# A change to a kernel

A Trainium2 kernel in raw Bass. Each change is traced through the code before it is run; then its result is given, and at the end why.

## The inputs

From the reference program:

~~~python
kernel_name = 'mk_decoder_postln_d2_seqx_r8_3d9e60'
~~~

The reference program's inputs, by name, type and shape:

~~~text
x: float32 [4, 256, 256]
ctx_2048: float32 [4, 256, 256]
L0_attn_Wq: float32 [256, 2048]
L0_attn_Wk: float32 [256, 2048]
L0_attn_Wv: float32 [256, 2048]
L0_attn_Wo: float32 [2048, 256]
L0_xattn_decay: float32 [1, 16, 1]
L0_ffn_norm_w: float32 [256]
L0_ffn_gate_w: float32 [32, 256]
L0_ffn_w13: float32 [32, 256, 256]
L0_ffn_w2: float32 [32, 128, 256]
L0_ffn_shared_gate_w: float32 [256, 128]
L0_ffn_shared_up_w: float32 [256, 128]
L0_ffn_shared_down_w: float32 [128, 256]
L1_attn_w_q: float32 [256, 2048]
L1_attn_w_kv: float32 [256, 1024]
L1_attn_w_dense: float32 [2048, 256]
L1_xattn_Wi: float32 [768, 16]
L1_xattn_bi: float32 [16]
L1_xattn_Wf: float32 [768, 16]
L1_xattn_bf: float32 [16]
L1_xattn_ln_scale: float32 [256]
L1_ffn_gate_weight: float32 [64, 256]
L1_ffn_inv_mapping: int32 [8, 8]
L1_ffn_mask_up_W: float32 [8, 256, 8]
L1_ffn_gate_W: float32 [8, 176, 256]
L1_ffn_gate_qa: float32 [8, 8, 8, 256]
L1_ffn_gate_qb: float32 [8, 8, 176, 8]
L1_ffn_gate_scale: float32 [8, 176]
L1_ffn_up_W: float32 [8, 176, 256]
L1_ffn_up_qa: float32 [8, 8, 8, 256]
L1_ffn_up_qb: float32 [8, 8, 176, 8]
L1_ffn_up_scale: float32 [8, 176]
L1_ffn_down_W: float32 [8, 256, 176]
L1_ffn_down_qa: float32 [8, 8, 8, 176]
L1_ffn_down_qb: float32 [8, 8, 256, 8]
L1_ffn_down_scale: float32 [8, 256]
L1_ffn_sh_gate_W: float32 [352, 256]
L1_ffn_sh_up_W: float32 [352, 256]
L1_ffn_sh_down_W: float32 [256, 352]
~~~

## The kernel

This version passes the check below. Parts that the changes do not touch are left out, as marked.

~~~python
from contextlib import ExitStack
import concourse.bass as bass
from concourse import mybir
import numpy as np
P = 128
B, S, D = 4, 256, 256
T = B * S
NT = T // P
DC = D // P
QT = S // P
HALF = T // 2
H, HD = 16, 128
CAUSAL = P + S
LN_EPS = 1e-5
LAG = 3
# ... lines 16 to 22 left out
AX = mybir.AxisListType.X
def at_least(eng, sem, count):
    if isinstance(count, int) and count <= 0:
        return
    eng.wait_ge(sem, count)
class Shared:
    pass
class Memory:
    def __init__(self, nc, stack):
        self.nc, self.stack = nc, stack
        self.sems = []
    def sb(self, name, shape, dt=F32):
        return self.stack.enter_context(self.nc.sbuf_tensor(name, shape, dt))
    def ps(self, name, shape, dt=F32):
        return self.stack.enter_context(self.nc.psum_tensor(name, shape, dt))
    def sem(self, name):
        if not self.sems:
            self.stack.callback(self.clear)
        self.sems.append(self.nc.alloc_semaphore(name=name))
        return self.sems[-1]
    def clear(self):
        for sem in self.sems:
            self.nc.gpsimd.sem_clear(sem)
            self.nc.release_semaphore(sem)
def product(pe, out, left, right, start=True, stop=True):
    pe.matmul(out, left[0], right[1], start=start, stop=False)
    pe.matmul(out, left[0], right[0], start=False, stop=False)
    return pe.matmul(out, left[1], right[0], start=False, stop=stop)
class Parts:
    def __init__(self, m, name, shape):
        self.h, self.l = m.sb(f"{name}_h", shape, F32R), m.sb(f"{name}_l", shape, F32R)
# ... lines 54 to 61 stand in the diff
        self.ssq = m.sb(f"{tag}_ssq", [P, NT])
        self.var = m.sb(f"{tag}_var", [P, NT])
        self.rstd = m.sb(f"{tag}_rstd", [P, NT])
        self.summed = m.sem(f"{tag}_summed")
# ... lines 66 to 69 left out
        self.normed = m.sem(f"{tag}_normed")
        self.k = k
    def mean(self, dve, tile, base=0):
        dve.wait_ge(self.summed, base + tile + 1)
        dve.tensor_scalar(self.nmean[:, tile:tile + 1], self.sum[:, tile:tile + 1], -1.0 / D, None,
                          ALU.mult).then_inc(self.centred, 1)
    def squares(self, act, tile):
        act.wait_ge(self.centred, tile + 1)
        at_least(act, self.squared, tile - 1)
        act.activation(self.sq[:, tile % 2, :], self.t[:, tile, :], ACT.Square, bias=self.nmean[:, tile:tile + 1],
                       accum_out=self.ssq[:, tile:tile + 1]).then_inc(self.squared, 1)
    def power(self, pool, tile, eps=LN_EPS):
        pool.wait_ge(self.squared, tile + 1)
        pool.tensor_scalar(self.var[:, tile:tile + 1], self.ssq[:, tile:tile + 1], 1.0 / D, eps,
                           ALU.mult, ALU.add).then_inc(self.var_done, 1)
        pool.wait_ge(self.var_done, tile + 1)
        pool.tensor_tensor(self.rstd[:, tile:tile + 1], self.var[:, tile:tile + 1], self.k.minus_half[:, 0:1],
                           ALU.pow).then_inc(self.rstd_done, 1)
    def apply(self, dve, tile):
        dve.wait_ge(self.rstd_done, tile + 1)
        dve.tensor_scalar(self.k.x[:, tile, :], self.t[:, tile, :], self.nmean[:, tile:tile + 1],
                          self.rstd[:, tile:tile + 1], ALU.add, ALU.mult).then_inc(self.normed, 1)
class WideNormState(NormState):
    LEAST, UNIT, MOST = 1e-15, 2.0 ** -64, 1e9
    def __init__(self, m, k, tag):
# ... lines 95 to 105 left out
        self.step = m.sem(f"{tag}_step")
        self.steps = 0
    def mean(self, dve, tile, eps=LN_EPS):
        one = slice(tile, tile + 1)
# ... lines 110 to 117 left out
        dve.tensor_scalar(self.scaled[:, one], self.amax[:, one], self.LEAST, None, ALU.max).then_inc(self.peaked_, 1)
# ... lines 119 to 121 left out
        dve.reciprocal(self.inv[:, one], self.scaled[:, one]).then_inc(self.inverted, 1)
# ... lines 123 to 127 left out
    def squares(self, act, tile):
        act.wait_ge(self.inverted, tile + 1)
        at_least(act, self.squared, tile - 1)
        act.activation(self.sq[:, tile % 2, :], self.t[:, tile, :], ACT.Square, scale=self.inv[:, tile:tile + 1],
                       accum_out=self.ssq[:, tile:tile + 1]).then_inc(self.squared, 1)
    def power(self, pool, tile):
        one = slice(tile, tile + 1)
# ... lines 135 to 140 left out
        chain(pool.tensor_scalar(self.var[:, one], self.ssq[:, one], 1.0 / D, self.eps_part[:, one], ALU.mult, ALU.add))
        chain(pool.tensor_tensor(self.rstd[:, one], self.var[:, one], self.k.minus_half[:, 0:1], ALU.pow))
        chain(pool.tensor_scalar(self.ok[:, one], self.reach2[:, one], self.ssq[:, one], 1.0, ALU.mult, ALU.is_lt))
        chain(pool.tensor_tensor(self.factor[:, one], self.rstd[:, one], self.ok[:, one], ALU.mult))
        pool.tensor_tensor(self.scaled[:, one], self.factor[:, one], self.inv[:, one], ALU.mult
                           ).then_inc(self.rstd_done, 1)
    def apply(self, dve, tile):
        dve.wait_ge(self.rstd_done, tile + 1)
        dve.tensor_scalar(self.k.x[:, tile, :], self.t[:, tile, :], self.scaled[:, tile:tile + 1], None, ALU.mult
                          ).then_inc(self.normed, 1)
# ... lines 151 to 159 stand in the diff
        self.rtotal = m.sb(f"{tag}_rtotal", [P, self.PROBS, QT])
        self.probsT = m.sb(f"{tag}_probsT", [P, 2, CAUSAL])
        self.score_ps = m.ps(f"{tag}_score_ps", [P, 2, 512])
        self.turn_ps = m.ps(f"{tag}_turn_ps", [P, 2, 512])
        self.mix_ps = m.ps(f"{tag}_mix_ps", [P, 2, 512])
# ... lines 165 to 168 left out
        self.normed = m.sem(f"{tag}_normed")
        self.turned = m.sem(f"{tag}_turned")
# ... lines 171 to 173 left out
    def scores(self, pe, n, b, q, key):
# ... lines 175 to 182 left out
    def turn(self, pe, n, b):
        r = b % 2
        pe.wait_ge(self.normed, n + 1)
# ... lines 186 to 189 left out
        last.then_inc(self.turned, 1)
    def mix(self, pe, n, b, v):
# ... lines 192 to 197 left out
    def maxima(self, dve, n, b):
# ... lines 199 to 204 left out
    def exps(self, act, n, b):
# ... lines 206 to 208 left out
        act.activation(self.probs[:, b, 0:P], self.score_ps[:, r, 0:P], ACT.Exp, bias=self.nmax[:, b, 0:1],
                       accum_out=self.total[:, b, 0:1])
        act.activation(self.probs[:, b, P:P + S], self.score_ps[:, r, P:P + S], ACT.Exp, bias=self.nmax[:, b, 1:2],
                       accum_out=self.total[:, b, 1:2]).then_inc(self.exped, 1)
    def divide(self, dve, n, b):
# ... lines 214 to 217 left out
        dve.tensor_scalar(self.probs[:, b, P:P + S], self.probs[:, b, P:P + S], self.rtotal[:, b, 1:2], None,
                          ALU.mult).then_inc(self.normed, 1)
    def keep_turned(self, act, n, b):
        act.wait_ge(self.turned, n + 1)
        at_least(act, self.mixed, n - 1)
        act.activation(self.probsT[:, b % 2, :], self.turn_ps[:, b % 2, 0:CAUSAL], ACT.Copy).then_inc(self.turned_kept, 1)
    def mixed_out(self, b, head):
        return self.k.ctxT[:, bass.ds(head, 1), b * S:(b + 1) * S].rearrange("p a s -> p (a s)")
    def keep_mixed_act(self, act, n, b, head):
        act.wait_ge(self.mixed, n + 1)
        act.activation(self.mixed_out(b, head), self.mix_ps[:, b % 2, 0:S], ACT.Copy).then_inc(self.mixed_kept, 1)
    def keep_mixed(self, dve, n, b, head):
        dve.wait_ge(self.mixed, n + 1)
        dve.tensor_copy(self.mixed_out(b, head), self.mix_ps[:, b % 2, 0:S]).then_inc(self.mixed_kept, 1)
def layer0_attention(nc, k, I):
    with ExitStack() as stack:
        m = Memory(nc, stack)
        ROT = 4
        w = m.sb("a0_w", [P, 2, 3, DC, HD])
        w_p = Parts(m, "a0_w", [P, 2, 2, DC, HD])
        x_h, x_l = m.sb("a0_x_h", [P, DC, T], F32R), m.sb("a0_x_l", [P, DC, T], F32R)
        qk = m.sb("a0_qk", [P, 2, 2, T])
        v = m.sb("a0_v", [P, 2, NT, HD])
        by_cos = k.h[:, :, :].rearrange("p t d -> p (t d)").rearrange("p (r s) -> p r s", r=ROT)
# ... lines 242 to 248 stand in the diff
        w_in = [m.sem("a0_w_in0"), m.sem("a0_w_in1")]
        qk_proj = m.sem("a0_qk_proj")
        v_proj = m.sem("a0_v_proj")
        rot_in = m.sem("a0_rot_in")
# ... lines 253 to 260 left out
        def heads(eng, emit):
# ... lines 262 to 268 left out
        with nc.Block() as block:
            @block.sync
            def _(sp):
                def load(h, par):
                    at_least(sp, v_proj, 2 * (h - 2) + 2)
                    for n, name in enumerate(("L0_attn_Wq", "L0_attn_Wk", "L0_attn_Wv")):
                        sp.dma_start(w[:, par, n], I[name][:, bass.ds(h * HD, HD)].rearrange("(c p) d -> p c d", p=P)
                                     ).then_inc(w_in[par], 16)
# ... lines 277 to 283 left out
            def _(pe):
                def project(h, pair, par, c):
# ... lines 286 to 304 left out
                    else:
                        tokens = slice(half * HALF, (half + 1) * HALF)
# ... lines 307 to 310 left out
                def mix(h, par, b):
                    if b % 2 == 0:
                        pe.wait_ge(v_kept, 2 * h + b // 2 + 1)
                    at.mix(pe, 4 * h + b, b, lambda j: v[:, par, 2 * b + j, :])
# ... lines 315 to 395 left out
                def cut_low(h, par):
                    for piece in range(2):
                        pool.wait_ge(w_high, 2 * h + piece + 1)
                        pool.tensor_tensor(w_p.l[:, par, piece], w[:, par, piece], w_p.h[:, par, piece], ALU.subtract
                                           ).then_inc(w_low, 1)
# ... lines 401 to 405 left out
                def emit(h, pair, par, first, last, ahead):
                    if ahead:
                        cut_low(h + 2, par)
                    if not last:
                        for c in NQK:
                            rotate(h + 1, c, 1 - par)
# ... lines 412 to 419 left out
                def cut_high(h, pair, par):
                    act.wait_ge(w_in[par], 48 * (pair + 1))
                    at_least(act, v_proj, 2 * (h - 1))
                    for piece in range(2):
                        act.activation(w_p.h[:, par, piece], w[:, par, piece], ACT.Copy).then_inc(w_high, 1)
# ... lines 425 to 461 left out
E0, TOP0, CAP, I0 = 32, 4, 2 * T * 4 // 32, 128
SLOTS = E0 * CAP
# ... lines 464 to 469 left out
        turn_ps = m.ps("t0_turn_ps", [P, 2, 512])
# ... lines 471 to 496 left out
        step = m.sem("r_step")
# ... lines 498 to 744 left out
def layer0_experts(nc, k, I):
    RING = 4
    with ExitStack() as stack:
# ... lines 748 to 756 left out
        turn_ps = m.ps("e_turn_ps", [P, 2, 512])
# ... lines 758 to 760 left out
        w_in = [m.sem(f"e_w_in{r}") for r in range(RING)]
        w2_in = [m.sem(f"e_w2_in{r}") for r in range(RING)]
        w_high, w_low = m.sem("e_w_high"), m.sem("e_w_low")
        stored = k.stored
        turned = m.sem("e_turned")
# ... lines 766 to 771 left out
        with nc.Block() as block:
# ... lines 773 to 812 left out
            def _(pool):
                def cut_low(e, r):
                    pool.wait_ge(w_high, e + 1)
                    pool.tensor_tensor(w13_p.l[:, r], w13[:, r], w13_p.h[:, r], ALU.subtract).then_inc(w_low, 1)
                with pool.Fori(0, E0 // RING) as rnd:
                    for r in range(RING):
                        cut_low(RING * rnd + r, r)
# ... lines 820 to 828 left out
            def _(pe):
                def turn(e, r, rnd):
# ... lines 831 to 867 left out
            def _(act):
# ... lines 869 to 872 left out
                def cut_high(e, r, rnd):
                    act.wait_ge(w_in[r], 16 * (rnd + 1))
                    at_least(act, up_done, e - RING + 1)
                    act.activation(w13_p.h[:, r], w13[:, r], ACT.Copy).then_inc(w_high, 1)
# ... lines 877 to 891 left out
            def _(dve):
# ... lines 893 to 902 left out
                def emit(rnd, first, last):
                    for r in range(RING):
# ... lines 905 to 909 left out
                        dve.tensor_tensor(actT[:, r % 2, :], silu[:, r % 2, :], up_ps[:, r % 2, CAP:2 * CAP], ALU.mult
                                          ).then_inc(act_done, 1)
                        if not (first and r == 0):
# ... lines 913 to 987 stand in the diff
    @block.scalar
    def _(act):
        if act_first:
            act_first(act)
        for t in range(NT + LAG + 1):
            if t < NT:
                ln.squares(act, t)
            u = t - LAG - 1
            if u >= 0:
                act.wait_ge(turned, u + 1)
                act.activation(k.xT[:, :, u * P:(u + 1) * P],
                               turn_ps[:, u % 2, 0:D].rearrange("p (c s) -> p c s", c=DC), ACT.Copy
                               ).then_inc(k.xT_ready, 1)
# ... lines 1001 to 1005 left out
    def _(pe):
        if extra_pe:
            extra_pe(pe)
        for t in range(NT):
            pe.wait_ge(ln.normed, t + 1)
            if t >= 2:
                pe.wait_ge(k.xT_ready, base + t - 1)
            for c in range(DC):
                last = pe.transpose(turn_ps[:, t % 2, c * P:(c + 1) * P], k.x[:, t, c * P:(c + 1) * P], k.ident[:, :])
            last.then_inc(turned, 1)
            if pe_after and t:
                pe.wait_ge(k.xT_ready, base + t)
                pe_after(pe, t - 1)
        if pe_after:
            pe.wait_ge(k.xT_ready, base + NT)
            pe_after(pe, NT - 1)
GROUPS = 4
HPG = H // GROUPS
# ... lines 1024 to 1171 stand in the diff
        y_ps = m.ps("p1_y_ps", [P, 2, 512])
        turn_ps = m.ps("p1_turn_ps", [P, 2, 512])
        ln = NormState(m, k, "ln_d")
        projected = m.sem("p1_projected")
        c_high, c_low = m.sem("p1_c_high"), m.sem("p1_c_low")
        turned = m.sem("p1_turned")
        with nc.Block() as block:
            def project(pe):
                pe.wait_ge(k.wo1_in, 16)
                for t in range(NT):
                    at_least(pe, ln.summed, t - 1)
                    for h in range(H):
# ... lines 1184 to 1186 left out
            def high(act):
                act.wait_ge(k.spread_in, 16)
                act.activation(k.spread[:, :, :, :, :].rearrange("p a b c r -> p (a b c r)"), k.spread_w, ACT.Copy)
                act.wait_ge(k.ctx1_in, k.ctx1_loads)
                for c in range(DC):
                    act.activation(k.c_p.h[:, c, :], k.cT[:, c, :], ACT.Copy).then_inc(c_high, 1)
            @block.vector
            def _(dve):
# ... lines 1195 to 1198 left out
                for t in range(NT):
                    dve.wait_ge(projected, t + 1)
                    dve.scalar_tensor_tensor(ln.t[:, t, :], y_ps[:, t % 2, 0:D], 1.0, k.x[:, t, :], ALU.mult,
                                             ALU.add, accum_out=ln.sum[:, t:t + 1]).then_inc(ln.summed, 1)
# ... lines 1203 to 1208 left out
            def _(pool):
                for t in range(NT):
                    ln.power(pool, t)
            norm_tail(block, k, ln, turn_ps, turned, project, act_first=high)
LH, LW = 16, 16
# ... lines 1214 to 1216 left out
ROWS = P // B
def stack_of(k, n):
    of_x, c, half = n // (2 * STACKS), n // 2 % STACKS, n % 2
    return (k.x_stack if of_x else k.key_stack)[:, c, half * HALF:(half + 1) * HALF]
def layer1_gates(nc, k, I):
    with ExitStack() as stack:
        m = Memory(nc, stack)
        i_ps, f_ps = m.ps("g_i_ps", [P, 512]), m.ps("g_f_ps", [P, 512])
        turn_ps = m.ps("g_turn_ps", [P, 512])
# ... lines 1226 to 1229 left out
        parts = m.sb("g_parts", [P, 3, CAUSAL], BF16)
        x_p = Parts(m, "g_x", [P, DC, T])
# ... lines 1232 to 1234 left out
        x_high, x_low = m.sem("g_x_high"), m.sem("g_x_low")
        stacked, kept_a, kept_v = m.sem("g_stacked"), m.sem("g_kept_a"), m.sem("g_kept_v")
        gates = m.sem("g_gates")
        step = m.sem("g_step")
# ... lines 1239 to 1246 left out
        turned = m.sem("g_turned")
        kept = m.sem("g_kept")
        v_zero = m.sem("g_v_zero")
        with nc.Block() as block:
            @block.tensor
            def _(pe):
# ... lines 1253 to 1262 left out
                for n in range(4 * STACKS):
# ... lines 1264 to 1268 left out
                    tokens = slice(half * HALF, (half + 1) * HALF)
# ... lines 1270 to 1339 left out
            def _(pool):
                pool.memset(k.nM_rows[:, :, :], 0.0).then_inc(v_zero, 1)
# ... lines 1342 to 1353 left out
def layer1_lstm(nc, k, I):
    RING = 3
    DECS = 6
    GROUP = P // VW
# ... lines 1358 to 1360 left out
    with ExitStack() as stack:
        m = Memory(nc, stack)
        dec = m.sb("l_dec", [P, DECS, CAUSAL])
        C = k.wo1[:, 0:12, :].rearrange("p a d -> p (a d)").rearrange("p (r s) -> p r s", r=2 * GROUP)
# ... lines 1365 to 1368 left out
        norm, normed, rnorm = (m.sb(f"l_{n}", [P, QT, LH]) for n in ("norm", "normed", "rnorm"))
# ... lines 1370 to 1374 left out
        turn_ps = m.ps("l_turn_ps", [P, 512])
# ... lines 1376 to 1385 left out
        turned = m.sem("l_turned")
        raw_kept = m.sem("l_raw_kept")
        h_read = m.sem("l_h_read")
        step = m.sem("l_step")
        var_done = m.sem("l_var_done")
        rstd_done = m.sem("l_rstd_done")
        STEPS = 11
        AT_HEAD = {9: (0, 1, 2, 3), 10: (4,), 11: (5, 6), 12: (7,), 13: (8,), 14: (9,)}
        with nc.Block() as block:
# ... lines 1395 to 1404 left out
            def _(pe):
# ... lines 1406 to 1453 left out
                for n in range(LH * B):
                    exponents(n + RING - 1)
                    products(n + 2)
                    G = n // GROUP - 1
# ... lines 1458 to 1466 left out
            def _(act):
# ... lines 1468 to 1479 left out
                for n in range(LH * B):
# ... lines 1481 to 1489 left out
                    G = n // GROUP - 2
# ... lines 1491 to 1582 left out
        turn_ps = m.ps("n1_turn_ps", [P, 2, 512])
        ln = NormState(m, k, "ln_e")
        turned = m.sem("n1_turned")
# ... lines 1586 to 1597 left out
            def _(pool):
                for t in range(NT):
                    ln.power(pool, t)
# ... lines 1601 to 1603 left out
SIDE = E1 // 2
# ... lines 1605 to 1631 left out
        turn_ps = m.ps("s_turn_ps", [P, 512])
# ... lines 1633 to 1652 left out
        step = m.sem("s_step")
# ... lines 1654 to 1660 left out
            def _(sp):
                sp.dma_start(inv_i[:, :], I["inv_mapping"].to_broadcast([P, E1])).then_inc(loaded, 16)
                k.ew.load(sp, 0)
                k.ew.load(sp, 1)
# ... lines 1665 to 1841 left out
        self.I = I
# ... lines 1843 to 1857 left out
        self.w_in = [m.sem("m_w_in0"), m.sem("m_w_in1")]
        self.ones_in = m.sem("m_ones_in")
        self.scaled = m.sem("m_scaled")
        self.w_high = m.sem("m_w_high")
        self.w_low = m.sem("m_w_low")
# ... lines 1863 to 1870 left out
        r, I = e % 2, self.I
        at_least(sp, self.w_low, PIECES1 * (e - 1))
        for dst, name, pattern in ((self.mu_w[:, r, :], "mu1", "p f -> p f"),
                                   (self.rep_w[:, r, :], "rep1", "p f -> p f"),
                                   (self.up_w[:, r], "up1", "(c p) f -> p c f"),
                                   (self.lora_w[:, r, :], "lora1", "p f -> p f"),
                                   (self.down_w[:, r], "down1", "(c p) f -> p c f"),
                                   (self.dqa_w[:, r], "dqa1", "(c p) f -> p c f")):
# ... lines 1879 to 1902 left out
        part, whole = self.pieces(e, piece)
# ... lines 1904 to 1913 left out
        part, whole = self.pieces(e, piece)
# ... lines 1915 to 1920 left out
        w_low = ew.w_low
# ... lines 1922 to 1953 left out
            def _(sp):
                for e in range(2, F1):
                    ew.load(sp, e)
            @block.gpsimd
            def _(pool):
                pool.memset(act1[:, :], 0.0).then_inc(cleared, 1)
                for e in range(1, F1):
                    ew.scale(pool, e)
                    for piece in range(PIECES1):
                        ew.low(pool, e, piece)
# ... lines 1964 to 2099 left out
                def add(n, q):
                    t = n % 2 * 4 + q
                    dve.wait_ge(down_done, 2 * n + q // 2 + 1)
                    at_least(dve, added, 4 * (n - 2) + q + 1)
                    dve.scalar_tensor_tensor(k.y[:, t, :], down_ps[:, q // 2, q % 2 * D:(q % 2 + 1) * D], k.scalar[:, t, n // 2:n // 2 + 1],
                                             k.y[:, t, :], ALU.mult, ALU.add).then_inc(added, 1)
# ... lines 2106 to 2145 left out
        ln = NormState(m, k, "ln_f")
# ... lines 2147 to 2160 left out
            def _(act):
                for t in range(NT):
                    ln.squares(act, t)
            @block.gpsimd
            def _(pool):
                for t in range(NT):
                    ln.power(pool, t)
            @block.sync
            def _(sp):
                for t in range(NT):
                    sp.wait_ge(ln.normed, t + 1)
                    sp.dma_start(y_out[:, t, :], k.x[:, t, :]).then_inc(stored, 16)
                sp.wait_ge(stored, 16 * NT)
def layer1(nc, k, I, O):
    with ExitStack() as stack:
        k.ctxT = Memory(nc, stack).sb("attnT1", [P, H, T])
# ... lines 2177 to 2207 left out
        def _(sp):
            sp.dma_start(k.sel[:, :, :], I["sel"]).then_inc(k.sel_in, 16)
            sp.dma_start(k.after_bf[:, :], I["after_bf"]).then_inc(k.sel_in, 16)
# ... lines 2211 to 2217 left out
    k.kv_in, k.wo1_in, k.ctx1_in = m.sem("kv_in"), m.sem("wo1_in"), m.sem("ctx1_in")
# ... lines 2219 to 2226 left out
    spread = np.zeros((P, 2, 2, 4, P), np.float32)
    for row in range(P):
# ... lines 2229 to 2238 left out
    after = np.where(np.arange(P)[:, None] > np.arange(P)[None, :], -1e30, 0.0)
    return {"sel": sel, "rep1": rep, "after_bf": np.concatenate([after, after], 1).astype(mybir.dt.np(BF16)),
            "spread": spread.reshape(P, -1), "iota1": np.tile(np.arange(E1, dtype=np.float32), (P, 1)),
# ... lines 2242 to 2277 left out
def load_inputs(nc, k, I):
    k.x_loads = DC * 16
    first = [(k.cos_q, "cos_q"), (k.sin_q, "sin_q"), (k.cos_k, "cos_k"), (k.sin_k, "sin_k"),
# ... lines 2281 to 2284 left out
        def _(sp):
            for c in range(DC):
                sp.dma_start(k.xT[:, c, :], I["xT"][c * P:(c + 1) * P, :]).then_inc(k.x_loaded, 16)
        @block.scalar
        def _(act):
            for dst, name in first:
                act.dma_start(dst[:, :], I[name]).then_inc(k.first_in, 16)
        @block.vector
        def _(dve):
            dve.memset(k.minus_half[:, :], -0.5)
            dve.memset(k.zeros[:, :], 0.0).then_inc(k.zeros_ready, 1)
# ... lines 2296 to 2301 left out
    for dst, name in loads:
# ... lines 2303 to 2307 left out
def build(nc, I, O):
    with ExitStack() as stack:
# ... lines 2310 to 2312 left out
        k.xT = m.sb("xT", [P, DC, T])
        k.cT = m.sb("cT", [P, DC, T])
        k.ident = m.sb("ident", [P, P])
# ... lines 2316 to 2325 left out
        k.weight = m.sb("weight", [P, NT, TOP0])
        k.to_slot = m.sb("to_slot", [P, NT, TOP0], I32)
        k.from_slot = m.sb("from_slot", [P, NT, TOP0], I32)
        k.slots = nc.dram_tensor("slots", [SLOTS, D], F32, kind="Internal").ap()
        k.out_slots = nc.dram_tensor("out_slots", [SLOTS, D], F32, kind="Internal").ap()
# ... lines 2331 to 2334 left out
        k.xT_ready, k.hT_ready = m.sem("xT_ready"), m.sem("hT_ready")
# ... lines 2336 to 2338 left out
        k.xT_count = 0
        k.spread_in = m.sem("spread_in")
        k.y_stored = m.sem("y_stored")
        k.sh1_in = m.sem("sh1_in")
        k.fetched = [m.sem(f"c_fetched{t}") for t in range(NT)]
# ... lines 2344 to 2356 left out
        k.wo1 = m.sb("wo1", [P, H, D])
        k.w_kv, k.c_tok, k.wo = k.hT, k.h, k.wo1
        layer0_experts(nc, k, I)
        k.c_stack = stack.enter_context(ExitStack())
        mc = Memory(nc, k.c_stack)
        k.c_p = Parts(mc, "c_p", [P, DC, T])
        k.spread_w, k.spread = k.hT[:, :, :].rearrange("p c t -> p (c t)"), mc.sb("spread", [P, 2, 2, 4, P], F32R)
        k.kv_stack = stack.enter_context(ExitStack())
# ... lines 2365 to 2371 stand in the diff
    ang = np.outer(np.arange(S, dtype=np.float32), freqs)
    cos, sin = (np.repeat(f(ang).astype(np.float32).T, 2, 0) for f in (np.cos, np.sin))
    sin[0::2] *= -1.0
    scale = np.float32(1.0 / np.sqrt(HD))
    mask = np.tile(np.where(np.arange(P)[None, :] > np.arange(P)[:, None], -1e30, 0.0), (1, 2))
    return {"ident": np.eye(P, dtype=np.float32), "ident_bf": np.eye(P).astype(mybir.dt.np(BF16)),
            "mask_bf": mask.astype(mybir.dt.np(BF16)), "cos_q": cos * scale, "cos_k": cos, "sin_q": sin * scale,
# ... lines 2379 to 2402 left out
    arrays, I = {}, {}
# ... lines 2404 to 2406 left out
        I[name] = nc.dram_tensor(f"in_{name}_dram", v.shape, mybir.dt.from_np(v.dtype), kind="ExternalInput").ap()
# ... lines 2408 to 2413 left out
~~~

## The check

Each version is built for the chip and then run in the instruction-level simulator with its race detector on. The run must end, and the outputs must be finite and agree with the reference within bounds. A version can fail by a data race, a semaphore race, a deadlock, NaN or inf, wrong values, a read of memory that it has not written, or a refusal by the build. The simulator fills memory that was never written with NaN and refuses most reads of bytes that still belong to an earlier tile. The race detector takes semaphore waits and drains, with what follows from them, as order. Queue order serves between TensorE's matmuls and transposes, except in the row-tile case below; on another engine it does not order a compute instruction's write after an earlier compute instruction's read, whatever the distance. It also counts as data races, when nothing orders them, two engines on one PSUM bank and 32-partition quadrant, reads included; two matmuls from different row tiles of one tiling mode into one bank and quadrant; and two Pool instructions in which different Q7 cores both read or both write the same 16 partitions, the cores being counted from each operand's start partition. A wait on an engine's compute instruction covers its earlier compute instructions. Most reads of SBUF or PSUM bytes last written under another tensor's name are refused, padding included.

## Change 1, to the kernel above

~~~diff
--- before.py
+++ after.py
@@ -54,8 +54,8 @@
     def __getitem__(self, at):
         return self.h[at], self.l[at]
 class NormState:
-    def __init__(self, m, k, tag):
-        self.t = m.sb(f"{tag}_t", [P, NT, D])
+    def __init__(self, m, k, tag, t=None):
+        self.t = t if t is not None else m.sb(f"{tag}_t", [P, NT, D])
         self.sq = m.sb(f"{tag}_sq", [P, 2, D])
         self.sum = m.sb(f"{tag}_sum", [P, NT])
         self.nmean = m.sb(f"{tag}_nmean", [P, NT])
@@ -151,9 +151,9 @@
 class Attend:
     PROBS = 4
     TURN, MIX, KEEP = 2, 3, 4
-    def __init__(self, m, k, tag):
+    def __init__(self, m, k, tag, spare):
         self.k = k
-        spare = k.y[:, 0:6, :].rearrange("p t d -> p (t d)")
+        spare = spare[:, 0:6, :].rearrange("p t d -> p (t d)")
         self.probs = spare.rearrange("p (r s) -> p r s", r=self.PROBS)
         self.nmax = m.sb(f"{tag}_nmax", [P, self.PROBS, QT])
         self.total = m.sb(f"{tag}_total", [P, self.PROBS, QT])
@@ -242,7 +242,7 @@
         swapped = k.hT[:, :, :].rearrange("p c t -> p (c t)").rearrange("p (r s) -> p r s", r=ROT)
         by_sin = m.sb("a0_by_sin", [P, 2, HALF])
         proj_ps = m.ps("a0_proj_ps", [P, 2, 512])
-        at = Attend(m, k, "a0")
+        at = Attend(m, k, "a0", k.y)
         squared = m.sem("a0_squared")
         x_high, x_low = m.sem("a0_x_high"), m.sem("a0_x_low")
         w_high, w_low = m.sem("a0_w_high"), m.sem("a0_w_low")
@@ -913,75 +913,6 @@
                             keep_out(e - 1, (r - 1) % RING, rnd - (r == 0))
                 rounds(dve, emit, peeled=2)
                 keep_out(E0 - 1, RING - 1, E0 // RING - 1)
-def layer0_combine(nc, k, I):
-    with ExitStack() as stack:
-        m = Memory(nc, stack)
-        got = m.sb("c_got", [P, NT, TOP0, D])
-        turn_ps = m.ps("c_turn_ps", [P, 2, 512])
-        ln = NormState(m, k, "ln_c")
-        kv_ps = m.ps("c_kv_ps", [P, 2, 512])
-        kv_proj = m.sem("c_kv_proj")
-        kv_kept = m.sem("c_kv_kept")
-        fetched = k.fetched
-        part = m.sem("c_part")
-        turned = m.sem("c_turned")
-        with nc.Block() as block:
-            @block.gpsimd
-            def _(pool):
-                for t in range(NT):
-                    for j in range(TOP0):
-                        pool.indirect_dma_start(got[:, t, j, :], None, k.out_slots[:, :],
-                                                bass.IndirectOffsetOnAxis(k.from_slot[:, t, j:j + 1], 0)
-                                                ).then_inc(fetched[t], 16)
-                    if t >= LAG:
-                        ln.power(pool, t - LAG)
-                for t in range(NT - LAG, NT):
-                    ln.power(pool, t)
-            @block.vector
-            def _(dve):
-                parts = 0
-                for t in range(NT):
-                    dve.wait_ge(fetched[t], TOP0 * 16)
-                    for j in range(TOP0):
-                        if j < TOP0 - 1:
-                            dve.scalar_tensor_tensor(k.y[:, t, :], got[:, t, j, :], k.weight[:, t, j:j + 1], k.y[:, t, :],
-                                                     ALU.mult, ALU.add).then_inc(part, 1)
-                            parts += 1
-                            dve.wait_ge(part, parts)
-                        else:
-                            dve.scalar_tensor_tensor(ln.t[:, t, :], got[:, t, j, :], k.weight[:, t, j:j + 1],
-                                                     k.y[:, t, :], ALU.mult, ALU.add,
-                                                     accum_out=ln.sum[:, t:t + 1]).then_inc(ln.summed, 1)
-                    ln.mean(dve, t)
-                    if t >= LAG:
-                        ln.apply(dve, t - LAG)
-                for t in range(NT - LAG, NT):
-                    ln.apply(dve, t)
-            def chunks(t):
-                half = t // 4
-                return [(None, t * P)] + [(g, half * HALF) for g in range(GROUPS) if t % 4 == 3]
-            starts = [sum(len(chunks(u)) for u in range(t)) for t in range(NT)]
-            def project(pe, t):
-                if t == 0:
-                    pe.wait_ge(k.kv_in, 16)
-                for i, (g, at) in enumerate(chunks(t)):
-                    n = starts[t] + i
-                    at_least(pe, kv_kept, n - 1)
-                    for c in range(DC):
-                        if g is None:
-                            last = pe.matmul(kv_ps[:, n % 2, :], k.xT[:, c, at:at + P], k.w_kv[:, c, KV:2 * KV],
-                                             start=c == 0, stop=c == DC - 1)
-                        else:
-                            last = pe.matmul(kv_ps[:, n % 2, :], k.w_kv[:, c, g * HD:(g + 1) * HD],
-                                             k.xT[:, c, at:at + HALF], start=c == 0, stop=c == DC - 1)
-                    last.then_inc(kv_proj, 1)
-            def keep(act, t):
-                for i, (g, at) in enumerate(chunks(t)):
-                    n = starts[t] + i
-                    act.wait_ge(kv_proj, n + 1)
-                    to = k.v1[:, t, :] if g is None else k.kT1[:, g, at:at + HALF]
-                    act.activation(to, kv_ps[:, n % 2, :], ACT.Copy).then_inc(kv_kept, 1)
-            norm_tail(block, k, ln, turn_ps, turned, pe_after=project, act_after=keep)
 def norm_tail(block, k, ln, turn_ps, turned, extra_pe=None, pe_after=None, act_after=None, act_first=None):
     base = k.xT_count
     k.xT_count += NT
@@ -1024,148 +955,251 @@
 KV = GROUPS * HD
 def layer1_prefetch(act, k, I):
     act.dma_start(k.w_kv[:, :, :], I["L1_attn_w_kv"].rearrange("(c p) e -> p c e", p=P)).then_inc(k.kv_in, 16)
-def layer1_loads(act, k, I):
-    act.dma_start(k.spread_w, I["spread"]).then_inc(k.spread_in, 16)
-    act.dma_start(k.wo1[:, :, :], I["L1_attn_w_dense"].rearrange("(h p) d -> p h d", p=P)).then_inc(k.wo1_in, 16)
+def layer1_loads(sp, k, I):
+    sp.dma_start(k.wo1[:, :, :], I["L1_attn_w_dense"].rearrange("(h p) d -> p h d", p=P)).then_inc(k.wo1_in, 16)
     for c in range(DC):
-        act.dma_start(k.cT[:, c, :], I["ctxT"][c * P:(c + 1) * P, :]).then_inc(k.ctx1_in, 16)
-    act.dma_start(k.c_tok[:, :, :], I["ctx_2048"].rearrange("b (t p) d -> p (b t) d", p=P)).then_inc(k.ctx1_in, 16)
+        sp.dma_start(k.cT[:, c, :], I["ctxT"][c * P:(c + 1) * P, :]).then_inc(k.ctx1_in, 16)
     for dst, name in k.loads1:
-        act.dma_start(dst, I[name]).then_inc(k.ctx1_in, 16)
+        sp.dma_start(dst, I[name]).then_inc(k.ctx1_in, 16)
 def layer1_attention(nc, k, I):
+    UNITS = B * H
+    STEPS = 2 * H
     with ExitStack() as stack:
         m = Memory(nc, stack)
         kT, v = k.kT1, k.v1
         w = m.sb("a1_w", [P, 2, DC, HD])
         w_p, x_p = Parts(m, "a1_w", [P, 2, DC, HD]), k.c_p
         q = k.xT
-        proj_ps = m.ps("a1_proj_ps", [P, 2, 512])
-        at = Attend(m, k, "a1")
+        ln = NormState(m, k, "ln_c", k.x)
+        job_ps = m.ps("a1_job_ps", [P, 2, 512])
+        at = Attend(m, k, "a1", k.h)
+        fetched = k.fetched
+        part = m.sem("a1_part")
         w_in = [m.sem("a1_w_in0"), m.sem("a1_w_in1")]
-        x_high, x_low = m.sem("a1_x_high"), m.sem("a1_x_low")
         w_high, w_low = m.sem("a1_w_high"), m.sem("a1_w_low")
-        q_proj = m.sem("a1_q_proj")
-        q_kept = m.sem("a1_q_kept")
-        def heads(eng, emit):
-            for g in range(GROUPS):
-                emit(g, 0, g, g == 0, False, True)
-            with eng.Fori(1, HPG - 1) as p:
-                for g in range(GROUPS):
-                    emit(GROUPS * p + g, p, g, False, False, True)
-            for g in range(GROUPS):
-                emit(H - GROUPS + g, HPG - 1, g, False, g == GROUPS - 1, g < GROUPS - 2)
+        x_low = m.sem("a1_x_low")
+        job_done, job_kept = m.sem("a1_job_done"), m.sem("a1_job_kept")
+        xT_base = k.xT_count
+        k.xT_count += NT
+        first = [("x", 0), ("v", 0), ("x", 1), ("v", 1), ("x", 2), ("v", 2), ("x", 3), ("k", 0), ("q", 0), ("v", 3)]
+        later = [("k", 1), ("k", 2), ("k", 3), ("x", 4), ("v", 4), ("x", 5), ("v", 5), ("x", 6), ("v", 6), ("x", 7),
+                 ("v", 7), ("k", 4), ("k", 5), ("k", 6), ("k", 7)]
+        beside = [[] for _ in range(UNITS)]
+        for u in range(UNITS):
+            if u % 2 == 0 and u // 2 + 1 < STEPS:
+                beside[u].append(("q", u // 2 + 1))
+            elif u // 2 < len(later):
+                beside[u].append(later[u // 2])
+        number = {job: i for i, job in enumerate(first + [job for jobs in beside for job in jobs])}
+        ADD, SQUARE, APPLY, LOW = ({first_u + 4 * t: 4 + t for t in range(4)} for first_u in (2, 3, 5, 8))
+        def got(t, j):
+            row = TOP0 * t + j
+            return k.ctxT[:, row // 2, HALF + row % 2 * D:HALF + (row % 2 + 1) * D]
+        def of(u):
+            return u // 2, u // 2 % H, u // (2 * H) * 2 + u % 2
         with nc.Block() as block:
             @block.sync
             def _(sp):
-                def load(step, p, g):
+                for step in range(STEPS):
                     at_least(sp, w_low, step - 1)
-                    sp.dma_start(w[:, g % 2], I["L1_attn_w_q"][:, bass.ds((g * HPG + p) * HD, HD)
-                                                               ].rearrange("(c p) d -> p c d", p=P)).then_inc(w_in[g % 2], 16)
-                for g in range(GROUPS):
-                    load(g, 0, g)
-                with sp.Fori(1, HPG) as p:
-                    for g in range(GROUPS):
-                        load(GROUPS * p + g, p, g)
+                    head = step % H
+                    sp.dma_start(w[:, step % 2], I["L1_attn_w_q"][:, head * HD:(head + 1) * HD
+                                                                  ].rearrange("(c p) d -> p c d", p=P)
+                                 ).then_inc(w_in[step % 2], 16)
+                    if step == 6:
+                        layer1_loads(sp, k, I)
+                    if step == 20:
+                        sp.wait_ge(job_kept, number["k", 7] + 1)
+                        sp.dma_start(k.spread_w, I["spread"]).then_inc(k.spread_in, 16)
+                sp.wait_ge(at.turned, UNITS)
+                sp.dma_start(k.c_tok[:, :, :], I["ctx_2048"].rearrange("b (t p) d -> p (b t) d", p=P)
+                             ).then_inc(k.ctx1_in, 16)
+            @block.gpsimd
+            def _(pool):
+                def gather(t):
+                    for j in range(TOP0):
+                        pool.indirect_dma_start(got(t, j), None, k.out_slots[:, :],
+                                                bass.IndirectOffsetOnAxis(k.from_slot[:, t, j:j + 1], 0)
+                                                ).then_inc(fetched[t], 16)
+                def cut_low(step):
+                    pool.wait_ge(w_high, step + 1)
+                    pool.tensor_tensor(w_p.l[:, step % 2], w[:, step % 2], w_p.h[:, step % 2], ALU.subtract
+                                       ).then_inc(w_low, 1)
+                gather(0)
+                gather(1)
+                ln.power(pool, 0)
+                gather(2)
+                ln.power(pool, 1)
+                gather(3)
+                ln.power(pool, 2)
+                cut_low(0)
+                cut_low(1)
+                ln.power(pool, 3)
+                gather(4)
+                cut_low(2)
+                gather(5)
+                cut_low(3)
+                ln.power(pool, 4)
+                gather(6)
+                cut_low(4)
+                cut_low(5)
+                gather(7)
+                ln.power(pool, 5)
+                cut_low(6)
+                cut_low(7)
+                ln.power(pool, 6)
+                cut_low(8)
+                cut_low(9)
+                ln.power(pool, 7)
+                for step in range(10, STEPS):
+                    cut_low(step)
             @block.tensor
             def _(pe):
-                def project(step, turn, par, half):
-                    if half == 0:
-                        pe.wait_ge(w_low, step + 1)
-                    if isinstance(step, int) and step == 0:
-                        pe.wait_ge(x_low, DC * (half + 1))
-                    at_least(pe, q_kept, 2 * step + half - 1)
-                    for c in range(DC):
-                        last = product(pe, proj_ps[:, half, :], w_p[:, par, c, :],
-                                       x_p[:, c, half * HALF:(half + 1) * HALF], c == 0, c == DC - 1)
-                    last.then_inc(q_proj, 1)
-                def mix(step, g, b):
-                    at.mix(pe, 4 * step + b, b, lambda j: v[:, 2 * b + j, g * HD:(g + 1) * HD])
-                project(0, 0, 0, 0)
-                project(0, 0, 0, 1)
-                def emit(step, p, g, first, last, ahead):
-                    for b in range(B):
-                        if b % 2 == 0:
-                            pe.wait_ge(q_kept, 2 * step + b // 2 + 1)
-                        at.scores(pe, 4 * step + b, b, lambda i, j: q[:, g % 2, b * S + i:b * S + j],
-                                  lambda i, j: kT[:, g, b * S + i:b * S + j])
-                        if not last and b < 2:
-                            turn = 2 * p + (g + 1) // 2
-                            project(step + 1, turn, (g + 1) % 2, b)
-                        if b >= at.TURN or not first:
-                            at.turn(pe, 4 * step + b - at.TURN, (b - at.TURN) % B)
-                        if b >= at.MIX:
-                            mix(step, g, b - at.MIX)
-                        elif not first:
-                            mix(step - 1, (g - 1) % GROUPS, B + b - at.MIX)
-                heads(pe, emit)
-                at.turn(pe, B * H - 2, B - 2)
-                mix(H - 1, GROUPS - 1, B - 3)
-                at.turn(pe, B * H - 1, B - 1)
-                mix(H - 1, GROUPS - 1, B - 2)
-                mix(H - 1, GROUPS - 1, B - 1)
-            @block.gpsimd
-            def _(pool):
-                def cut_low(step, par):
-                    pool.wait_ge(w_high, step + 1)
-                    pool.tensor_tensor(w_p.l[:, par], w[:, par], w_p.h[:, par], ALU.subtract).then_inc(w_low, 1)
-                cut_low(0, 0)
-                cut_low(1, 1)
-                def emit(step, p, g, first, last, ahead):
-                    if ahead:
-                        cut_low(step + 2, g % 2)
-                heads(pool, emit)
+                def job(kind, which):
+                    i = number[kind, which]
+                    out = job_ps[:, i % 2, :]
+                    at_least(pe, job_kept, i - 1)
+                    if kind == "x":
+                        pe.wait_ge(ln.normed, which + 1)
+                        for c in range(DC):
+                            last = pe.transpose(out[:, c * P:(c + 1) * P], k.x[:, which, c * P:(c + 1) * P],
+                                                k.ident[:, :])
+                    elif kind == "v":
+                        pe.wait_ge(k.xT_ready, xT_base + which + 1)
+                        if which == 0:
+                            pe.wait_ge(k.kv_in, 16)
+                        for c in range(DC):
+                            last = pe.matmul(out, k.xT[:, c, which * P:(which + 1) * P], k.w_kv[:, c, KV:2 * KV],
+                                             start=c == 0, stop=c == DC - 1)
+                    elif kind == "k":
+                        half, g = divmod(which, GROUPS)
+                        pe.wait_ge(k.xT_ready, xT_base + 4 * half + 4)
+                        for c in range(DC):
+                            last = pe.matmul(out, k.w_kv[:, c, g * HD:(g + 1) * HD],
+                                             k.xT[:, c, half * HALF:(half + 1) * HALF], start=c == 0, stop=c == DC - 1)
+                    else:
+                        half = which // H
+                        pe.wait_ge(w_low, which + 1)
+                        pe.wait_ge(x_low, 4 * half + 4)
+                        for c in range(DC):
+                            last = product(pe, out, w_p[:, which % 2, c, :], x_p[:, c, half * HALF:(half + 1) * HALF],
+                                           c == 0, c == DC - 1)
+                    last.then_inc(job_done, 1)
+                def mix(u):
+                    step, head, b = of(u)
+                    g = head // HPG
+                    at.mix(pe, u, u % 4, lambda j: v[:, 2 * b + j, g * HD:(g + 1) * HD])
+                for one in first:
+                    job(*one)
+                for u in range(UNITS):
+                    step, head, b = of(u)
+                    if u % 2 == 0:
+                        pe.wait_ge(job_kept, number["q", step] + 1)
+                    if u == 1:
+                        pe.wait_ge(job_kept, number["v", 3] + 1)
+                    at.scores(pe, u, u % 4, lambda i, j: q[:, step % 2, u % 2 * S + i:u % 2 * S + j],
+                              lambda i, j: kT[:, head // HPG, b * S + i:b * S + j])
+                    for one in beside[u]:
+                        job(*one)
+                    if u >= at.TURN:
+                        at.turn(pe, u - at.TURN, (u - at.TURN) % 4)
+                    if u >= at.MIX:
+                        mix(u - at.MIX)
+                at.turn(pe, UNITS - 2, (UNITS - 2) % 4)
+                mix(UNITS - 3)
+                at.turn(pe, UNITS - 1, (UNITS - 1) % 4)
+                mix(UNITS - 2)
+                mix(UNITS - 1)
             @block.vector
             def _(dve):
-                for half in range(2):
-                    tokens = slice(half * HALF, (half + 1) * HALF)
-                    for c in range(DC):
-                        dve.wait_ge(x_high, DC * half + c + 1)
-                        dve.tensor_tensor(x_p.l[:, c, tokens], k.xT[:, c, tokens], x_p.h[:, c, tokens], ALU.subtract
-                                          ).then_inc(x_low, 1)
-                def emit(step, p, g, first, last, ahead):
-                    for b in range(B):
-                        n = 4 * step + b
-                        at.maxima(dve, n, b)
-                        if b or not first:
-                            at.divide(dve, n - 1, (b - 1) % B)
-                        if not first:
-                            before = (g - 1) * HPG + p if g else (GROUPS - 1) * HPG + p - 1
-                            at.keep_mixed(dve, n - at.KEEP, b, before)
-                heads(dve, emit)
-                at.divide(dve, B * H - 1, B - 1)
-                for b in range(B):
-                    at.keep_mixed(dve, B * H - B + b, b, H - 1)
+                parts = [0]
+                def add(t):
+                    dve.wait_ge(fetched[t], TOP0 * 16)
+                    for j in range(TOP0 - 1):
+                        dve.scalar_tensor_tensor(k.y[:, t, :], got(t, j), k.weight[:, t, j:j + 1], k.y[:, t, :],
+                                                 ALU.mult, ALU.add).then_inc(part, 1)
+                        parts[0] += 1
+                        dve.wait_ge(part, parts[0])
+                    dve.scalar_tensor_tensor(ln.t[:, t, :], got(t, TOP0 - 1), k.weight[:, t, TOP0 - 1:TOP0],
+                                             k.y[:, t, :], ALU.mult, ALU.add, accum_out=ln.sum[:, t:t + 1]
+                                             ).then_inc(ln.summed, 1)
+                    ln.mean(dve, t)
+                def low(t):
+                    cells = slice(t * P, (t + 1) * P)
+                    dve.wait_ge(job_kept, number["x", t] + 1)
+                    dve.tensor_tensor(x_p.l[:, :, cells], k.xT[:, :, cells], x_p.h[:, :, cells], ALU.subtract
+                                      ).then_inc(x_low, 1)
+                add(0)
+                ln.apply(dve, 0)
+                for t in range(1, 4):
+                    add(t)
+                    low(t - 1)
+                    ln.apply(dve, t)
+                low(3)
+                for u in range(UNITS):
+                    at.maxima(dve, u, u % 4)
+                    if u:
+                        at.divide(dve, u - 1, (u - 1) % 4)
+                    if u >= at.KEEP:
+                        step, head, b = of(u - at.KEEP)
+                        at.keep_mixed(dve, u - at.KEEP, b, head)
+                    if u in ADD:
+                        add(ADD[u])
+                    if u in APPLY:
+                        ln.apply(dve, APPLY[u])
+                    if u in LOW:
+                        low(LOW[u])
+                at.divide(dve, UNITS - 1, (UNITS - 1) % 4)
+                for u in range(UNITS - at.KEEP, UNITS):
+                    step, head, b = of(u)
+                    at.keep_mixed(dve, u, b, head)
             @block.scalar
             def _(act):
-                def keep_q(step, par, half):
-                    act.wait_ge(q_proj, 2 * step + half + 1)
-                    act.activation(q[:, par, half * HALF:(half + 1) * HALF], proj_ps[:, half, :], ACT.Copy,
-                                   scale=HD ** -0.5).then_inc(q_kept, 1)
-                def cut_high(step, turn, par):
-                    act.wait_ge(w_in[par], 16 * (turn + 1))
-                    at_least(act, q_proj, 2 * (step - 1))
-                    act.activation(w_p.h[:, par], w[:, par], ACT.Copy).then_inc(w_high, 1)
-                for half in range(2):
-                    tokens = slice(half * HALF, (half + 1) * HALF)
-                    for c in range(DC):
-                        act.activation(x_p.h[:, c, tokens], k.xT[:, c, tokens], ACT.Copy).then_inc(x_high, 1)
-                    cut_high(half, 0, half)
-                keep_q(0, 0, 0)
-                keep_q(0, 0, 1)
-                layer1_loads(act, k, I)
-                def emit(step, p, g, first, last, ahead):
-                    for b in range(B):
-                        n = 4 * step + b
-                        at.exps(act, n, b)
-                        if b == 0 and ahead:
-                            cut_high(step + 2, 2 * p + g // 2 + 1, g % 2)
-                        if not last and b < 2:
-                            keep_q(step + 1, (g + 1) % 2, b)
-                        if b >= at.TURN or not first:
-                            at.keep_turned(act, n - at.TURN, (b - at.TURN) % B)
-                heads(act, emit)
-                at.keep_turned(act, B * H - 2, B - 2)
-                at.keep_turned(act, B * H - 1, B - 1)
+                def keep(kind, which):
+                    i = number[kind, which]
+                    from_ = job_ps[:, i % 2, :]
+                    act.wait_ge(job_done, i + 1)
+                    if kind == "x":
+                        cells = slice(which * P, (which + 1) * P)
+                        both = from_[:, 0:D].rearrange("p (c s) -> p c s", c=DC)
+                        act.activation(k.xT[:, :, cells], both, ACT.Copy).then_inc(k.xT_ready, 1)
+                        done = act.activation(x_p.h[:, :, cells], both, ACT.Copy)
+                    elif kind == "v":
+                        done = act.activation(v[:, which, :], from_, ACT.Copy)
+                    elif kind == "k":
+                        half, g = divmod(which, GROUPS)
+                        done = act.activation(kT[:, g, half * HALF:(half + 1) * HALF], from_, ACT.Copy)
+                    else:
+                        done = act.activation(q[:, which % 2, 0:HALF], from_, ACT.Copy, scale=HD ** -0.5)
+                    done.then_inc(job_kept, 1)
+                def cut_high(step):
+                    act.wait_ge(w_in[step % 2], 16 * (step // 2 + 1))
+                    if step >= 2:
+                        act.wait_ge(job_done, number["q", step - 2] + 1)
+                    act.activation(w_p.h[:, step % 2], w[:, step % 2], ACT.Copy).then_inc(w_high, 1)
+                ln.squares(act, 0)
+                keep("x", 0)
+                for t in range(1, 4):
+                    ln.squares(act, t)
+                    keep("v", t - 1)
+                    if t == 3:
+                        cut_high(0)
+                        cut_high(1)
+                    keep("x", t)
+                for one in first[-3:]:
+                    keep(*one)
+                for u in range(UNITS):
+                    at.exps(act, u, u % 4)
+                    if u % 2 == 0 and u // 2 + 2 < STEPS:
+                        cut_high(u // 2 + 2)
+                    for one in beside[u]:
+                        keep(*one)
+                    if u >= at.TURN:
+                        at.keep_turned(act, u - at.TURN, (u - at.TURN) % 4)
+                    if u in SQUARE:
+                        ln.squares(act, SQUARE[u])
+                at.keep_turned(act, UNITS - 2, (UNITS - 2) % 4)
+                at.keep_turned(act, UNITS - 1, (UNITS - 1) % 4)
 def layer1_project(nc, k, I):
     with ExitStack() as stack:
         m = Memory(nc, stack)
@@ -2365,7 +2399,6 @@
         mk = Memory(nc, k.kv_stack)
         k.kT1 = mk.sb("kT1", [P, GROUPS, T])
         k.v1 = mk.sb("v1", [P, NT, KV])
-        layer0_combine(nc, k, I)
         layer1(nc, k, I, O)
 def constants():
     freqs = (1.0 / 10000.0 ** (np.arange(0, HD, 2, dtype=np.float32) / HD)).astype(np.float32)
~~~

### Trace

1. The hunks, in order.
   - `NormState.__init__` takes an optional `t`, and `a1` passes `k.x`, so `ln.t` is `k.x`.
   - `Attend` takes `spare`. Layer 0 passes `k.y` as before, layer 1 passes `k.h`.
   - `layer0_combine` and its call go, with its `norm_tail`, its `got` buffer and its turn/kv PSUM.
   - `layer1_loads` moves to the sync queue. `spread_w` and `c_tok` are now loaded separately.
   - `layer1_attention` is rewritten. A job stream x/v/k/q goes through `job_ps` (2 banks), with `job_done`/`job_kept`. Gathers land in `k.ctxT`, units are numbered 0..63, and `q = k.xT` stays.

2. `Attend` spare: `k.h[:, 0:6, :]` is 6*256 = 1536 columns = 4 slots of 384. `c_tok` is the same tensor `k.h`, and its DMA comes after `sp.wait_ge(at.turned, UNITS)`. That value needs all 64 turns, the last readers of `probs`. This closes.

3. In-place norm: does `apply` overwrite `k.x` while ACT still squares it? `squares` increments `squared`, `power` waits for `squared >= tile+1`, and `apply` waits for `rstd_done >= tile+1`. ACT's read therefore precedes the DVE write. The DVE write in `add` is covered by `mean`'s wait on `summed`. Closed.

4. Gather destination: `got(t, j)` is `k.ctxT[:, row // 2, HALF + row % 2 * D : ...]`. Row 31 gives head slot 15, columns 768..1023, which is in bounds. Attention writes columns 512 and up only for b >= 2, which by `of(u)` is u >= 32. The last `add(7)` is at u = 14, and its reads finish before DVE's own waits on `part` and, in `mean`, `summed`. Closed.

5. Job numbering: `first` gives x0=0, v0=1, x1=2, v1=3, x2=4, v2=5, x3=6, k0=7, q0=8, v3=9. ACT keeps x0; v0,x1; v1,x2; v2,(cut_high 0,1),x3; k0,q0,v3, the same order. PE's `at_least(pe, job_kept, i - 1)` means job i-2 is kept before bank i%2 is reused. Closed.

6. Does the prologue deadlock? Pool's `cut_low(0)` needs ACT's `cut_high(0)`, which follows `squares(3)` and keep v2. `squares(3)` needs `add(3)`, which comes after DVE's `apply(2)`, which needs `power(2)`; Pool issues that before `cut_low(0)`. `power(3)` then needs only `squares(3)`, and `apply(3)` and x3 follow. q0 needs `w_low` 1 and `x_low` 4, which `low(0..3)` supply. No cycle.

7. A middle trip for tile 4: `add(4)` at u=2, `squares(4)` at u=3, `power(4)` after `cut_low(3)` (its `cut_high(3)` is at u=2), `apply(4)` at u=5, x4 beside u=7, `low(4)` at u=8. Tile 7: add 14, squares 15, apply 17, x7 at u=19, low 20. `cut_low(6)` sits behind `power(5)`, which needs squares at u=7, and q6 is at u=10. For the last q, q31 is beside u=60, and `cut_high(31)` is at ACT u=58. No cycle.

8. Weights: the load of step s waits for `w_low >= s-1`, so `cut_low(s-2)` is done with that half of `w`. `cut_high(s)` waits for the `job_done` of q(s-2), which read `w_p`. `spread_w` overlays `w_kv` and waits until k7 is kept. Closed.

9. PSUM: `job_ps`, `score_ps`, `turn_ps` and `mix_ps` take two banks each, eight in all, which fits the eight that the Trainium skill's PSUM page gives per partition. The attention gains only small norm tiles in SBUF (`sq` is 2 KiB), while the 32 KiB `got` goes; no full total can be formed.

10. Now `q = k.xT`. ACT's q keep writes `q[:, which % 2, 0:HALF]`, which for q0 is `k.xT[:, 0, 0:512]`. Those bytes are also channel chunk 0 of tokens 0..511, written by `act.activation(k.xT[:, :, cells], both, ACT.Copy)` for tiles 0..3. Who still reads them as the normalized input?
    - `low(0..3)`: q0's product waits for `x_low >= 4`, so these reads are over. Closed.
    - v0, v1, v2, k0: PE jobs before q0. ACT's wait for `job_done >= 9` covers PE's earlier instructions. Closed.
    - v3, job 9, issued after q0: it reads `k.xT[:, c, 384:512]` for c = 0 and 1.
    - k1, k2, k3, beside u=1, 3, 5: each reads `k.xT[:, c, 0:512]`.

11. Is v3's read ordered against q0's keep? PE's waits for v3 are `job_kept >= 8`, met by jobs 0..7 (k0 is the eighth), and `xT_ready >= xT_base + 4`, met by x3. Neither needs q0 kept. ACT's keep q0 waits for `job_done >= 9`, which q0's last matmul gives, and not v3's value 10. So PE reads `k.xT[:, 0, 384:512]` for v3 while ACT may write `k.xT[:, 0, 0:512]`. Both can start as soon as q0 is done. The Trainium skill's overview page says that engines run in parallel unless a semaphore stands between them, and none does here. Finding: a data race on SBUF.

12. Could the address ranges differ? `k.xT` is `[P, DC, T]` with DC = 2, q's row is `which % 2` = 0, and v3's first chunk is c = 0. Columns 384..511 overlap exactly. The old code had finished all K/V projections in `layer0_combine` before q was written, so there the sharing was free.

13. Values suffer as well. At u=0 PE waits for `job_kept >= number["q", 0] + 1`, so by k1 at u=1 chunk 0 holds q0, and k1 multiplies `w_kv` by q. Likewise q1, beside u=0, is numbered before k1, and its keep writes `k.xT[:, 1, 0:512]` with no order against k1's read at u=1. That is a further race, and wrong keys follow for groups 1..3. The second half (columns 512..1023) is not touched by q, so v4..v7 and k4..k7 are sound.

14. Ranking: the build finds no illegal operand in the printed lines, and no wait cycle arises. The first fault reached is the unordered pair of ACT's keep of q0 and PE's v3 read, in the prologue. It is unordered on every schedule, and the race detector judges by order. The wrong K for groups 1..3 comes later. The forecast is a data race.

Verdict before the run: it fails with a data race (chance of passing: 3 in 100).

### Result

The version failed with a data race.

~~~text
RaceCondition: Single-core race (core 0)
WRITE(xT) without proper synchronization with prior op READ(xT) which is PE instruction #1979, but this WRITE is only synchronized with PE instructions through #1978.
Prior Instruction I-4172 :  PE Matmult wait:S[xT_ready]>=4 out=[dt.float32@a1_job_ps_set+512:[[1024, 128], [1, 512]]] in=[dt.float32@hT_set+512:[[2048, 128], [1, 512]], dt.float32@xT_set+384:[[2048, 128], [1, 128]]] start_tensor_calc=True stop_tensor_calc=False tile_size=(128, 128) tile_position=(0, 0) 
Current Instruction I-6223 : ACT Activation wait:S[a1_job_done]>=9 out=[dt.float32@xT_set:[[2048, 128], [1, 512]]] in=[dt.float32@a1_job_ps_set:[[1024, 128], [1, 512]], 0, 0.08838834764831845, 0] func=ActivationFunctionType.Copy  update:S[a1_job_kept]++1
~~~

## Trying a fix

Steps 10 to 13 already found this fault. ACT #I-6223 is q0's keep, held only by `a1_job_done` >= 9; PE #1979 (I-4172, `xT_set+384`) is v3's first matmul, just past the covered #1978. Moving only v3 would leave step 13's overwritten K inputs, so q needs storage outside `k.xT`.

~~~diff
--- before.py
+++ after.py
@@ -958,6 +958,4 @@
 def layer1_loads(sp, k, I):
     sp.dma_start(k.wo1[:, :, :], I["L1_attn_w_dense"].rearrange("(h p) d -> p h d", p=P)).then_inc(k.wo1_in, 16)
-    for c in range(DC):
-        sp.dma_start(k.cT[:, c, :], I["ctxT"][c * P:(c + 1) * P, :]).then_inc(k.ctx1_in, 16)
     for dst, name in k.loads1:
         sp.dma_start(dst, I[name]).then_inc(k.ctx1_in, 16)
@@ -970,5 +968,5 @@
         w = m.sb("a1_w", [P, 2, DC, HD])
         w_p, x_p = Parts(m, "a1_w", [P, 2, DC, HD]), k.c_p
-        q = k.xT
+        q = k.cT
         ln = NormState(m, k, "ln_c", k.x)
         job_ps = m.ps("a1_job_ps", [P, 2, 512])
@@ -1013,4 +1011,6 @@
                         sp.dma_start(k.spread_w, I["spread"]).then_inc(k.spread_in, 16)
                 sp.wait_ge(at.turned, UNITS)
+                for c in range(DC):
+                    sp.dma_start(k.cT[:, c, :], I["ctxT"][c * P:(c + 1) * P, :]).then_inc(k.ctx1_in, 16)
                 sp.dma_start(k.c_tok[:, :, :], I["ctx_2048"].rearrange("b (t p) d -> p (b t) d", p=P)
                              ).then_inc(k.ctx1_in, 16)
~~~

With q in `k.cT`, `k.xT` stays intact for every V and K job. The `ctxT` loads now wait for all 64 turns, which follow the last score reads of q on PE, and the number of increments on `ctx1_in` is unchanged. No SBUF is added, which matters beside the 64 KiB `attnT1`. The remaining risk is a left-out user of `k.cT`, or a second fault hidden behind the first; the printed waits show neither. Chance of passing: 82 in 100.

The patched version passed the check.

The run confirms that `k.cT` can hold q, with the `ctxT` loads after all 64 turns, in the simulator; the patched version was not run on a chip. The patch cures the fault, since q and `k.xT` no longer share bytes. It gives up most of the overlap of the two `ctxT` loads with the attention, since only work after the last turn, such as the last mixes, can still run beside them, but it keeps the job stream, gathers and in-place norm. Storage outside `k.xT` was one choice and not a need: by the printed code, v3 and k1 to k3 could instead all be issued before q0, since q uses only columns 0 to 511 (not run). No run tested the moved loads apart from q's move.

## Why change 1 failed

A write over shared bytes has to be ordered after every read of their old contents, including a read by a job that is issued later; this follows from the check's rule that waits and drains are order between engines. Before the change `layer0_combine` finished all K and V projections before q was written into `k.xT`. By the Trainium skill's overview page, engines run in parallel unless a semaphore orders them, so a chip could also corrupt v3, and k1 to k3 would read queries as input (not run).

The trace in hindsight. Steps 10 and 11 decided it, and both hold: the shared `k.xT` bytes, and ACT's wait of 9 against v3 as job 9. Step 13's second fault, queries read by k1 to k3 and q1's keep against k1, was never reached; the patched version lacks it because q left `k.xT`. The patched version keeps the numbering, the gathers and the in-place norm, and its pass settles the doubts closed in steps 3 to 9 for the simulator. Step 9's space total was not formed, and the patch adds no SBUF.

To carry over. When a change interleaves phases that used to run one after the other, list every buffer reused between them and check that each write into it is ordered after every read of the old contents, including reads by jobs issued later.
